# Vision transformer block with causal attention and a routed mixture of experts

A Trainium2 kernel in raw Bass, and a series of changes to it. Each change is traced through the code, then its result is given.

Five engine streams run in one block, and explicit semaphores order every transfer of data between them. The first phase walks 22 groups of up to three images; each `turn` overlaps the embedding of one group, the attention of the group before it, and the output projection, shared expert and routing of the group before that. Routed rows are scattered by indirect DMA into `slots` in DRAM, and the residual rows are stored into `acc[0]`. The second phase walks 64 experts with four `xrow` buffers and two copies of the later buffers, and Pool adds each expert's rows into `acc[0]` or `acc[1]` with an accumulating indirect DMA. At the end the vector engine sums the two accumulators for the output.

## The inputs

The reference program's inputs, by name, type and shape:

~~~text
x: float32 [64, 3, 96, 96]
L0_tok_W: float32 [256, 768]
L0_tok_b: float32 [256]
L0_tok_cls_token: float32 [1, 1, 256]
L0_tok_pos_embedding: float32 [1, 37, 256]
L0_attn_Wq: float32 [256, 256]
L0_attn_Wk: float32 [256, 256]
L0_attn_Wv: float32 [256, 256]
L0_attn_Wo: float32 [256, 256]
L0_attn_bo: float32 [256]
L0_ffn_router_w: float32 [64, 256]
L0_ffn_w_gate: float32 [64, 256, 192]
L0_ffn_w_up: float32 [64, 256, 192]
L0_ffn_w_down: float32 [64, 192, 256]
L0_ffn_ws_gate_up: float32 [256, 384]
L0_ffn_ws_down: float32 [192, 256]
~~~

## The kernel

This version passes the check below. Parts that the changes do not touch are left out, as marked.

~~~python
from contextlib import ExitStack
import concourse.bass as bass
from concourse import mybir
F32 = mybir.dt.float32
BF16 = mybir.dt.bfloat16
U32 = mybir.dt.uint32
I32 = mybir.dt.int32
ALU = mybir.AluOpType
ACT = mybir.ActivationFunctionType
AX = mybir.AxisListType.X
P = 128
BANK = 512
IMAGES, CH, SIDE, PATCH = 64, 3, 96, 16
PS = SIDE // PATCH
NP = PS * PS
S = NP + 1
D = 256
KD = D // P
H, HD = 16, 16
GI = 3
R = GI * S
GROUPS = -(-IMAGES // GI)
T = IMAGES * S
HC = H // KD
PH = 3
PC = -(-H // PH)
VW = HD + 1
E, TOPK, F, CAP = 64, 8, 192, 128
FC, FP = 2, F // 2
SLOTS = E * CAP
ROW = D + E + 1
NEG = -1e30
EPS = 1e-5
PAIR_ROWS = 2 * GI * CH * PS
PT_C = 2 * GI * S
HALF = 2
XCH = CH * HALF
RING = 16
EW = 2 * KD * F + FC * D
# ... lines 40 to 46 left out
        self.rows = self.images * S
def vit_kernel(nc, x, W, b, cls, pos, Wq, Wk, Wv, Wo, bo, router_w, w_gate, w_up, w_down, ws_gate_up, ws_down, out):
    ctx = ExitStack()
    with ctx:
        def sb(name, shape, dt=F32):
            return ctx.enter_context(nc.sbuf_tensor(name, shape, dt))
        def sem(name):
            return ctx.enter_context(nc.semaphore(name))
        slots = nc.dram_tensor("slots", [SLOTS, ROW], F32, kind="Internal").ap()
        acc = [nc.dram_tensor(f"acc{i}", [T + P, D], F32, kind="Internal").ap() for i in range(2)]
        ident = sb("ident", [P, P])
        before = sb("before", [P, R], BF16)
        ones = sb("ones", [P, R], BF16)
        headmask = sb("headmask", [P, HC])
        third = sb("third", [P, PC, PH])
        tri = sb("tri", [P, GI, S])
        causal = sb("causal", [P, S])
        posb = sb("posb", [P, D])
        posadd = sb("posadd", [P, D])
        bo_sb = sb("bo_sb", [P, D])
        base = sb("base", [P, E])
        halfneg = sb("halfneg", [P, 1])
        spare = sb("spare", [P, 1])
        empty = sb("empty", [P, ROW])
        wraw = sb("wraw", [P, KD, CH * PATCH * PATCH])
        rraw = sb("rraw", [E, D])
        wT = sb("wT", [P, XCH, D])
        wqk = sb("wqk", [P, KD, 2 * D])
        wv = sb("wv", [P, KD, D])
        wo = sb("wo", [P, KD, D])
        rT = sb("rT", [P, KD, E])
        wsgu = sb("wsgu", [P, KD, 2 * F])
        wsd = sb("wsd", [FP, FC, D])
        xraw = sb("xraw", [PAIR_ROWS, PATCH * SIDE])
        xw = sb("xw", [PAIR_ROWS, PS, PATCH * PATCH])
        pT = sb("pT", [P, XCH, PT_C])
        h = [sb(f"h{u}", [P, D]) for u in range(2)]
        hb = [sb(f"hb{u}", [P, D]) for u in range(2)]
        st1 = sb("st1", [P, 6])
        mv1 = sb("mv1", [P, 2])
        ve1 = sb("ve1", [P, 1])
        rs1 = sb("rs1", [P, 1])
        xn = sb("xn", [P, D])
        xnT = sb("xnT", [P, KD, GI, PH, S])
        qz = sb("qz", [P, KD, GI, R])
# ... lines 92 to 135 left out
        ps = ctx.enter_context(nc.psum_tensor("ps", [P, 8, BANK], F32))
# ... lines 137 to 139 left out
        small_landed = sem("small_landed")
        consts_made = sem("consts_made")
        zeros_made = sem("zeros_made")
        masks_made = sem("masks_made")
# ... lines 144 to 204 left out
        top2_ready = sem("top2_ready")
        idx_ready = sem("idx_ready")
        scattered = [sem(f"scattered{u}") for u in range(2)]
        gu_done = sem("gu_done")
        tanh_ready = sem("tanh_ready")
        g1_ready = sem("g1_ready")
        hs_ready = sem("hs_ready")
        down_done = sem("down_done")
        res_ready = sem("res_ready")
        res_stored = [sem(f"res_stored{u}") for u in range(2)]
        ew_landed = [sem(f"ew_landed{u}") for u in range(2)]
        row_landed = [sem(f"row_landed{c}") for c in range(4)]
        row_turned = sem("row_turned")
        xT_ready = sem("xT_ready")
        e_gu_done = sem("e_gu_done")
        silu_ready = sem("silu_ready")
        hh_ready = sem("hh_ready")
        hh_turned = sem("hh_turned")
        hT_ready = sem("hT_ready")
        e_down_done = sem("e_down_done")
        ysc_ready = sem("ysc_ready")
        added = [sem(f"added{u}") for u in range(2)]
        waits_carried = sem("waits_carried")
        out_ready = sem("out_ready")
        out_stored = sem("out_stored")
        block = ctx.enter_context(nc.Block())
        CONSTS = 19
        SMALL = 16 * (2 * GI + 2)
        WEIGHTS = 16 * 10
        PAIRS = GROUPS // 2
        EPAIRS = E // 2
        def x_pair(pair, images):
            rows = images * CH * PS
            src = x.rearrange("n c (r i) w -> (n c r) (i w)", i=PATCH)
            return xraw[0:rows, :], src[bass.ds(pair * PAIR_ROWS, rows), :]
        MAIN = T // P
        OUT_PARTS = [(P, r, 6) for r in range(0, MAIN, 6)] + [(T - MAIN * P, MAIN, 1)]
        sums_landed = [sem(f"sums_landed{n}") for n in range(len(OUT_PARTS))]
        flat = ew[:, :, :].rearrange("p a b -> p (a b)")
        def out_tile(k, n):
            parts, at, rows = OUT_PARTS[n]
            lo = (k * (MAIN + 1) + at) * D
            return flat[0:parts, lo:lo + rows * D]
        def out_rows(dram, n):
            parts, at, rows = OUT_PARTS[n]
            if at == MAIN:
                return dram[MAIN * P:T, :]
            return dram[0:MAIN * P, :].rearrange("(p r) d -> p r d", p=P)[:, at:at + rows, :].rearrange("p r d -> p (r d)")
        @block.sync
        def _(sp):
# ... lines 255 to 269 left out
            def load_x(pair, images=2 * GI):
                sp.wait_ge(x_sorted, pair)
                sp.dma_start(*x_pair(pair, images)).then_inc(x_landed, 16)
# ... lines 273 to 279 left out
            def store_res(g):
                sp.wait_ge(res_ready, g.q + 1)
                sp.dma_start(acc[0][bass.ds(g.q * R, g.rows), :], res[g.u][0:g.rows, :]).then_inc(res_stored[g.u], 16)
# ... lines 283 to 285 left out
            store_res(Group(0, 0))
            with sp.Fori(1, 4) as j:
                for u in range(2):
                    pair = 2 * j + u
# ... lines 290 to 293 left out
                    store_res(Group(pair, -2))
            for pair in range(RING // 2, PAIRS):
                load_x(pair, min(2 * GI, IMAGES - 2 * GI * pair))
                store_res(Group(0, 2 * pair - 3))
                store_res(Group(0, 2 * pair - 2))
            for q in range(2 * PAIRS - 3, GROUPS):
                store_res(Group(0, q))
            sp.wait_ge(slots_cleared, 48)
            for u in range(2):
                sp.wait_ge(scattered[u], 16 * TOPK * PAIRS)
            def load_row(e, c):
                sp.dma_start(xrow[c][:, :], slots[bass.ds(e * CAP, CAP), :]).then_inc(row_landed[c], 16)
# ... lines 306 to 308 left out
            def more_experts(m, n):
                sp.wait_ge(e_down_done, 4 * m + 2 * n + 2)
                sp.wait_ge(ew_landed[n], 48 * (m + RING // 4))
                load_experts(2 * m + n + RING // 2, n, (4 * m + 2 * n) % RING)
            def next_rows(m, cs):
                for c in cs:
                    sp.wait_ge(added[c % 2], 16 * (2 * m + c // 2 + 1))
                    load_row(4 * m + 4 + c, c)
            with sp.Fori(0, (E - RING) // 4) as m:
                for n in range(2):
                    next_rows(m, (2 * n, 2 * n + 1))
                    more_experts(m, n)
            with sp.Fori((E - RING) // 4, E // 4 - 1) as m:
                next_rows(m, range(4))
            for u in range(2):
                sp.wait_ge(added[u], 16 * E // 2)
                sp.wait_ge(res_stored[u], 16 * PAIRS)
            for n, (parts, at, rows) in enumerate(OUT_PARTS):
                for k in range(2):
# ... lines 328 to 333 left out
        def _(pool):
            made = [0]
            def step(ins):
                made[0] += 1
                ins.then_inc(consts_made, 1)
            def done():
                pool.wait_ge(consts_made, made[0])
            step(pool.memset(ident[:, :], 0.0))
            step(pool.memset(ones[:, :], 1.0))
# ... lines 343 to 345 left out
            step(pool.memset(tri[:, :, :], 0.0))
            step(pool.memset(halfneg[:, :], -0.5))
            step(pool.memset(empty[:, :], 0.0))
            step(pool.iota(base[:, :], [[-CAP, E]], base=SLOTS, channel_multiplier=0,
# ... lines 350 to 357 left out
            step(pool.affine_select(out=headmask[:, :], in_=headmask[:, :], compare_op=ALU.is_ge, fill=0.0, base=0,
                                    pattern=[[-HD, HC]], channel_multiplier=1))
            step(pool.affine_select(out=third[:, :, :], in_=third[:, :, :], compare_op=ALU.is_ge, fill=0.0, base=0,
                                    pattern=[[0, PC], [-S, PH]], channel_multiplier=1))
            step(pool.affine_select(out=tri[:, :, :], in_=tri[:, :, :], compare_op=ALU.is_ge, fill=NEG, base=0,
                                    pattern=[[-S, GI], [-1, S]], channel_multiplier=1))
            step(pool.iota(empty[:, ROW - 1:ROW].bitcast(I32), [[0, 1]], base=T, channel_multiplier=1))
            done()
            step(pool.affine_select(out=headmask[:, :], in_=headmask[:, :], compare_op=ALU.is_ge, fill=0.0,
                                    base=HD - 1, pattern=[[HD, HC]], channel_multiplier=-1))
            step(pool.affine_select(out=third[:, :, :], in_=third[:, :, :], compare_op=ALU.is_ge, fill=0.0,
                                    base=S - 1, pattern=[[0, PC], [S, PH]], channel_multiplier=-1))
            assert made[0] == CONSTS
            def rstd(g, ve, rs, var_ready, ready):
                pool.wait_ge(var_ready, g.q + 1)
                pool.tensor_tensor(rs[0:g.rows, :], ve[0:g.rows, :], halfneg[0:g.rows, :], ALU.pow).then_inc(ready, 1)
            def add_bo(g):
                pool.wait_ge(h_ready, g.q + 1)
                if not (isinstance(g.q, int) and g.q < 2):
                    pool.wait_ge(h2_ready, g.q - 1)
                pool.tensor_tensor(hb[g.u][0:g.rows, :], h[g.u][0:g.rows, :], bo_sb[0:g.rows, :],
                                   ALU.add).then_inc(hb_ready, 1)
            def constant_wait():
                pool.wait_ge(consts_made, CONSTS)
            def scatter(g):
                constant_wait()
                pool.wait_ge(row_ready, g.q + 1)
                pool.wait_ge(idx_ready, g.q + 1)
                for k in range(TOPK):
                    pool.indirect_dma_start(
                        slots, bass.IndirectOffsetOnAxis(ap=idx[g.u][0:g.rows, k:k + 1], axis=0),
                        xs[g.u][0:g.rows, :], None, bounds_check=SLOTS - 1, oob_is_err=False,
                    ).then_inc(scattered[g.u], 16)
            def turn(b, c):
                here = 2 * b + c
                known = isinstance(here, int)
                if not known or 0 <= here - 1 < GROUPS:
                    rstd(Group(b, c - 1), ve2, rs2, ln2_var, ln2_rstd)
                if not known or here + 1 < GROUPS:
                    g = Group(b, c + 1)
                    rstd(g, ve1, rs1, ln1_var, ln1_rstd)
                    add_bo(g)
                if not known or 0 <= here - 2 < GROUPS:
                    if known and here == 2:
                        pool.wait_ge(slots_cleared, 48)
                    scatter(Group(b, c - 2))
            pool.wait_ge(small_landed, SMALL)
            for i in range(-1, 3):
                turn(0, i)
            with pool.Fori(1, PAIRS - 2) as b:
                turn(b, 1)
                turn(b, 2)
            for i in range(GROUPS - 3, GROUPS + 2):
                turn(0, i)
            def add(e, u, c):
                pool.wait_ge(ysc_ready, e + 1)
                if not isinstance(e, int) or e >= 2:
                    pool.wait_ge(added[u], 8 * (e - u))
                if not isinstance(e, int) or e >= 1:
                    pool.wait_ge(waits_carried, e)
                pool.tensor_tensor(spare[:, :], halfneg[:, :], halfneg[:, :], ALU.add).then_inc(waits_carried, 1)
                pool.indirect_dma_start(
                    acc[u], bass.IndirectOffsetOnAxis(ap=xrow[c][:, ROW - 1:ROW].bitcast(U32), axis=0),
                    ysc[u][:, :], None, compute_op=ALU.add,
                ).then_inc(added[u], 16)
            for u in range(2):
                pool.wait_ge(res_stored[u], 16 * PAIRS)
            for c in range(4):
                add(c, c % 2, c)
            with pool.Fori(1, E // 4) as m:
                for c in range(4):
                    add(4 * m + c, c % 2, c)
        @block.scalar
        def _(act):
            act.wait_ge(consts_made, CONSTS)
            act.wait_ge(x_landed, 16)
            act.dma_start(slots.rearrange("(e p) c -> p e c", p=P),
                          empty[:, :].unsqueeze(1).broadcast_to([P, E, ROW])).then_inc(slots_cleared, 16)
            act.dma_start(acc[1].rearrange("(a p) c -> p a c", p=FP),
                          empty[0:FP, 0:D].unsqueeze(1).broadcast_to([FP, (T + P) // FP, D])).then_inc(slots_cleared, 16)
            act.dma_start(acc[0][T:T + P, :], empty[:, 0:D]).then_inc(slots_cleared, 16)
            for n in range(4):
                act.wait_ge(wT_turned, n + 1)
# ... lines 441 to 446 left out
            def sort_x(pair, images):
                rows = images * CH * PS
                act.wait_ge(x_landed, 16 * (pair + 1))
                if not (isinstance(pair, int) and pair == 0):
                    act.wait_ge(patches_turned, 4 * pair)
                nc.scalar.activation(xw[0:rows, :, :].rearrange("p w (i j) -> p w i j", i=PATCH),
                                     xraw[0:rows, :].rearrange("p (i w j) -> p w i j", i=PATCH, w=PS),
                                     ACT.Copy).then_inc(x_sorted, 1)
# ... lines 455 to 490 left out
            def copy_cxT(g):
                act.wait_ge(cx_turned, g.q + 1)
                if not (isinstance(g.q, int) and g.q == 0):
                    act.wait_ge(wo_done, g.q)
                nc.scalar.activation(cxT[:, :, 0:g.rows], ps[:, 1, 0:KD * R].rearrange("p (k r) -> p k r", k=KD)[:, :, 0:g.rows],
                                     ACT.Copy).then_inc(cxT_ready, 1)
            def copy_xn2T(g):
                act.wait_ge(xn2_turned, g.q + 1)
                if not (isinstance(g.q, int) and g.q == 0):
                    act.wait_ge(gu_done, g.q)
                nc.scalar.activation(xn2T[:, :, 0:g.rows], ps[:, 1, 0:KD * R].rearrange("p (k r) -> p k r", k=KD)[:, :, 0:g.rows],
                                     ACT.Copy).then_inc(xn2T_ready, 1)
# ... lines 503 to 517 left out
            def route_exp(g):
                act.wait_ge(shifted_ready, g.q + 1)
                if not (isinstance(g.q, int) and g.q == 0):
                    act.wait_ge(em_ready, g.q)
                nc.scalar.activation(ex[0:g.rows, :], shifted[0:g.rows, :], ACT.Exp).then_inc(ex_ready, 1)
            def shared_tanh(g):
                act.wait_ge(gu_done, g.q + 1)
                if not (isinstance(g.q, int) and g.q == 0):
                    act.wait_ge(g1_ready, g.q)
                nc.scalar.activation(th[:, :, 0:g.rows], ps[0:FP, 0, 0:2 * R].rearrange("p (k r) -> p k r", k=2)[:, :, 0:g.rows],
                                     ACT.Tanh, scale=0.5).then_inc(tanh_ready, 1)
            def turn(b, c):
                here = 2 * b + c
                known = isinstance(here, int)
                front = not known or here + 1 < GROUPS
                mid = not known or 0 <= here < GROUPS
                back = not known or 0 <= here - 1 < GROUPS
                pair = b + (c + 1) // 2
                images = 2 * GI
                if isinstance(pair, int):
                    images = min(images, IMAGES - 2 * GI * pair)
                turning = c % 2 == 1 and images > 0 and front
                if turning:
                    copy_patches(pair, 0, images)
                if mid:
                    copy_q(Group(b, c))
                if back:
                    copy_cxT(Group(b, c - 1))
                if turning:
                    for n in range(1, 4):
                        copy_patches(pair, n, images)
                if back:
                    copy_xn2T(Group(b, c - 1))
                if mid:
                    exp_probs(Group(b, c))
                if back:
                    shared_tanh(Group(b, c - 1))
                    route_exp(Group(b, c - 1))
                if mid:
                    copy_probT(Group(b, c))
                if front:
                    copy_xnT(Group(b, c + 1))
                if c % 2 == 0 and (not known or 2 * pair + 2 < GROUPS):
                    sort_x(pair + 1, 2 * GI if not known else min(2 * GI, IMAGES - 2 * GI * (pair + 1)))
            act.wait_ge(masks_made, 4)
            sort_x(0, 2 * GI)
            turn(0, -1)
            turn(0, 0)
            with act.Fori(0, PAIRS - 2) as b:
                turn(b, 1)
                turn(b, 2)
            for i in range(GROUPS - 3, GROUPS + 1):
                turn(0, i)
            def copy_xT(e, u):
                act.wait_ge(row_turned, e + 1)
                if not isinstance(e, int) or e >= 2:
                    act.wait_ge(e_gu_done, e - 1)
                nc.scalar.activation(xT[u][:, :, :].rearrange("p k r -> p (k r)"), ps[:, 2 + u, 0:KD * P],
                                     ACT.Copy).then_inc(xT_ready, 1)
            def silu(e, u):
                act.wait_ge(e_gu_done, e + 1)
                if not isinstance(e, int) or e >= 2:
                    act.wait_ge(hh_ready, e - 1)
                nc.scalar.activation(sg[u][:, :], ps[:, u, 0:F], ACT.Silu).then_inc(silu_ready, 1)
            def copy_hT(e, u):
                act.wait_ge(hh_turned, e + 1)
                if not isinstance(e, int) or e >= 2:
                    act.wait_ge(e_down_done, e - 1)
                nc.scalar.activation(hT[u][:, :, :].rearrange("p k r -> p (k r)"), ps[0:FP, 4 + u, 0:FC * P],
                                     ACT.Copy).then_inc(hT_ready, 1)
            def expert(e, u, more=True):
                silu(e, u)
                if more:
                    copy_xT(e + 1, 1 - u)
                copy_hT(e, u)
            copy_xT(0, 0)
            expert(0, 0)
            expert(1, 1)
            with act.Fori(1, E // 2 - 1) as m:
                expert(2 * m, 0)
                expert(2 * m + 1, 1)
# ... lines 599 to 601 left out
        def _(pe):
            pe.wait_ge(consts_made, CONSTS)
            pe.wait_ge(w_landed, WEIGHTS)
            pe.wait_ge(small_landed, SMALL)
# ... lines 606 to 641 left out
            def turn_two(g, src, done):
                for k in range(KD):
                    ins = nc.tensor.transpose(ps[:, 1, k * R:k * R + g.rows], src[0:g.rows, k * P:(k + 1) * P],
                                              ident[0:g.rows, 0:g.rows])
                ins.then_inc(done, 1)
# ... lines 647 to 692 left out
            def context(g):
                pe.wait_ge(probT_ready, g.q + 1)
                pe.wait_ge(masked, g.q + 1)
                for c in range(PC):
                    rows = min(PH * S, H * S - c * PH * S)
                    wide = PH * VW
                    ins = nc.tensor.matmul(
                        ps[0:g.rows, 5 + c // 3, 0:GI * 3 * wide].rearrange("p (i c w) -> p i c w", i=GI, c=3)[
                            :, 0:g.images, c % 3, :],
                        probT[0:rows, c, 0:g.rows],
                        vz[0:rows, 0:g.images, c * PH:(c + 1) * PH, :].rearrange("p i h d -> p i (h d)"),
                        start=True, stop=True)
                ins.then_inc(pv_done, 1)
# ... lines 706 to 720 left out
            def turn_xn2(g):
                pe.wait_ge(xn2_ready, g.q + 1)
                pe.wait_ge(cxT_ready, g.q + 1)
                turn_two(g, xs[g.u], xn2_turned)
# ... lines 725 to 749 left out
            def places(g):
                pe.wait_ge(chosen_ready, g.q + 1)
                pe.wait_ge(earlier_ready, g.q + 1)
                pe.wait_ge(logits_ready, g.q + 1)
                nc.tensor.matmul(ps[0:g.rows, 4, 0:E], before[0:g.rows, 0:g.rows], chosen[g.u][0:g.rows, :],
                                 start=True, stop=False)
                nc.tensor.matmul(ps[0:g.rows, 4, 0:E], ones[0:R, 0:g.rows], earlier[g.u][0:R, :],
                                 start=False, stop=True).then_inc(places_done, 1)
            def turn(b, c):
                here = 2 * b + c
                known = isinstance(here, int)
                front = not known or here + 1 < GROUPS
                mid = not known or 0 <= here < GROUPS
                back = not known or 0 <= here - 1 < GROUPS
                pair = b + (c + 1) // 2
                images = 2 * GI
                if isinstance(pair, int):
                    images = min(images, IMAGES - 2 * GI * pair)
                turning = c % 2 == 1 and images > 0 and front
                if turning:
                    turn_patches(pair, 0, images)
                if mid:
                    project_qk(Group(b, c))
                if back:
                    turn_cx(Group(b, c - 1))
                if turning:
                    turn_patches(pair, 1, images)
                if mid:
                    project_v(Group(b, c))
                if turning:
                    turn_patches(pair, 2, images)
                if back:
                    project_o(Group(b, c - 1))
                if mid:
                    scores(Group(b, c), 0)
                if turning:
                    turn_patches(pair, 3, images)
                if mid:
                    scores(Group(b, c), 1)
                if back:
                    turn_xn2(Group(b, c - 1))
                if front:
                    embed(Group(b, c + 1))
                if back:
                    route(Group(b, c - 1))
                    shared_up(Group(b, c - 1))
                if mid:
                    turn_probs(Group(b, c))
                if front:
                    turn_xn(Group(b, c + 1))
                if back:
                    shared_down(Group(b, c - 1))
                    places(Group(b, c - 1))
                if mid:
                    context(Group(b, c))
            turn(0, -1)
            turn(0, 0)
            with pe.Fori(0, PAIRS - 2) as b:
                turn(b, 1)
                turn(b, 2)
            for i in range(GROUPS - 3, GROUPS + 1):
                turn(0, i)
            pe.wait_ge(res_ready, GROUPS)
            pe.wait_ge(room_ready, GROUPS)
            def turn_rows(e, c, lap):
                pe.wait_ge(row_landed[c], 16 * (lap + 1))
                if not isinstance(e, int) or e >= 2:
                    pe.wait_ge(xT_ready, e - 1)
                for k in range(KD):
                    ins = nc.tensor.transpose(ps[:, 2 + c % 2, k * P:(k + 1) * P], xrow[c][:, k:D:KD], ident[:, :])
                ins.then_inc(row_turned, 1)
            def gate_up(e, c, lap, slot):
                u = c % 2
                pe.wait_ge(xT_ready, e + 1)
                pe.wait_ge(ew_landed[c // 2], 48 * (lap + 1))
                if not isinstance(e, int) or e >= 2:
                    pe.wait_ge(hh_ready, e - 1)
                w = ew[:, slot, 0:2 * KD * F].rearrange("p (m k f) -> p m k f", m=2, k=KD)
                for k in range(KD):
                    ins = nc.tensor.matmul(ps[:, u, 0:2 * F], xT[u][:, k, :], w[:, :, k, :],
                                           start=(k == 0), stop=(k == KD - 1))
                ins.then_inc(e_gu_done, 1)
            def turn_hidden(e, u):
                pe.wait_ge(hh_ready, e + 1)
                if not isinstance(e, int) or e >= 2:
                    pe.wait_ge(hT_ready, e - 1)
                for k in range(FC):
                    ins = nc.tensor.transpose(ps[0:FP, 4 + u, k * P:(k + 1) * P], hh[u][:, k:F:FC], ident[:, :])
                ins.then_inc(hh_turned, 1)
            def down(e, u, slot):
                pe.wait_ge(hT_ready, e + 1)
                if not isinstance(e, int) or e >= 2:
                    pe.wait_ge(ysc_ready, e - 1)
                for k in range(FC):
# ... lines 844 to 857 left out
            experts(0, first=True)
            with pe.Fori(1, E // 4 - 1) as m:
                experts(m)
            experts(E // 4 - 1, last=True)
            down(E - 1, 1, (E - 1) % RING)
        @block.vector
        def _(dve):
            V = nc.vector
            V.memset(qz[:, :, :, :], 0.0).then_inc(zeros_made, 1)
            V.memset(vz[:, :, :, :], 0.0).then_inc(zeros_made, 1)
            V.memset(pT[:, :, :], 0.0).then_inc(zeros_made, 1)
            V.memset(earlier[0][:, :], 0.0).then_inc(earlier_ready, 1)
            dve.wait_ge(consts_made, CONSTS)
            dve.wait_ge(zeros_made, 3)
            for i in range(GI):
                V.tensor_copy(vz[:, i, :, HD], third[0:R, :, :].rearrange("p c r -> p (c r)")).then_inc(masks_made, 1)
            V.tensor_scalar(causal[:, :], tri[:, 0, :], third[:, 0, 0:1], None, ALU.mult).then_inc(dve_const, 1)
            for i in range(1, GI):
                dve.wait_ge(dve_const, i)
                V.scalar_tensor_tensor(out=causal[:, :], in0=tri[:, i, :], scalar=third[:, 0, i:i + 1],
                                       in1=causal[:, :], op0=ALU.mult, op1=ALU.add).then_inc(dve_const, 1)
            dve.wait_ge(small_landed, SMALL)
            dve.wait_ge(w_landed, WEIGHTS)
            V.tensor_tensor(posb[0:R, :], posb[0:R, :], posadd[0:R, :], ALU.add).then_inc(masks_made, 1)
            dve.wait_ge(masks_made, 4)
            dve.wait_ge(dve_const, GI)
            def at(g, t):
                return t[0:g.rows]
            def constant_wait():
                dve.wait_ge(consts_made, CONSTS)
            def norm(g, src, st, mv, ve, stats, mean, var):
                V.bn_stats(st[0:g.rows, :], src).then_inc(stats, 1)
                constant_wait()
                dve.wait_ge(stats, g.q + 1)
                V.bn_aggr(mv[0:g.rows, :], st[0:g.rows, :]).then_inc(mean, 1)
                dve.wait_ge(mean, g.q + 1)
                V.tensor_scalar(ve[0:g.rows, :], mv[0:g.rows, 1:2], EPS, None, ALU.add).then_inc(var, 1)
            def tokens(g):
                r = g.rows
                dve.wait_ge(embedded, g.q + 1)
                if not (isinstance(g.q, int) and g.q < 2):
                    dve.wait_ge(hb_ready, g.q - 1)
                V.tensor_tensor(h[g.u][0:r, :], ps[0:r, 7, 0:D], posb[0:r, :], ALU.add).then_inc(h_ready, 1)
                dve.wait_ge(h_ready, g.q + 1)
                norm(g, h[g.u][0:r, :], st1, mv1, ve1, ln1_stats, ln1_mean, ln1_var)
            def normed(g):
                r = g.rows
                dve.wait_ge(ln1_rstd, g.q + 1)
                if not (isinstance(g.q, int) and g.q == 0):
                    dve.wait_ge(xn_turned, g.q)
                V.tensor_scalar(xn[0:r, :], h[g.u][0:r, :], mv1[0:r, 0:1], rs1[0:r, 0:1], ALU.subtract,
                                ALU.mult).then_inc(xn_ready, 1)
            def copy_v(g):
                n = g.images
                dve.wait_ge(v_done, g.q + 1)
# ... lines 913 to 920 left out
            def softmax(g):
                r = g.rows
                dve.wait_ge(scores_done, g.q + 1)
                for c in range(KD):
                    ins = V.tensor_tensor(sm[0:r, c * HC:(c + 1) * HC, :],
                                          ps[0:r, 5 + c, 0:HC * S].rearrange("p (h s) -> p h s", h=HC),
                                          causal[0:r, :].unsqueeze(1).broadcast_to([r, HC, S]), ALU.add)
                ins.then_inc(masked, 1)
                dve.wait_ge(masked, g.q + 1)
# ... lines 930 to 935 left out
            def gather_context(g):
                r = g.rows
                dve.wait_ge(pv_done, g.q + 1)
                wide = PH * VW
                o = ps[0:r, 5:7, 0:3 * GI * wide].rearrange("p a (i w) -> p a i w", i=GI)
                s4 = ctxsum[0:r, :, :].rearrange("p (a w) d -> p a (w d)", a=2)
                V.tensor_scalar(s4, o[:, :, 0, :], third[0:r, 0, 0:1], None, ALU.mult).then_inc(sum_a, 1)
                for i in range(1, g.images):
                    dve.wait_ge((sum_a, sum_b)[i - 1], g.q + 1)
                    V.scalar_tensor_tensor(out=s4, in0=o[:, :, i, :], scalar=third[0:r, 0, i:i + 1], in1=s4,
                                           op0=ALU.mult, op1=ALU.add).then_inc((sum_b, sum_ready)[i - 1], 1)
                if g.images == 1:
                    dve.wait_ge(sum_a, g.q + 1)
                    V.tensor_copy(rden[0:r, 0:1], ctxsum[0:r, 0:1, 0]).then_inc(sum_ready, 1)
                dve.wait_ge(sum_ready, g.q + 1)
                V.reciprocal(rden[0:r, :], ctxsum[0:r, 0:H, HD]).then_inc(rden_ready, 1)
                dve.wait_ge(rden_ready, g.q + 1)
                if not (isinstance(g.q, int) and g.q == 0):
                    dve.wait_ge(cx_turned, g.q)
                V.tensor_tensor(cx[0:r, :, :], ctxsum[0:r, 0:H, 0:HD], rden[0:r, :].unsqueeze(2).broadcast_to([r, H, HD]),
                                ALU.mult).then_inc(cx_ready, 1)
            def residual(g):
                r = g.rows
                dve.wait_ge(wo_done, g.q + 1)
                dve.wait_ge(hb_ready, g.q + 1)
                V.tensor_tensor(h2[g.u][0:r, :], ps[0:r, 4, 0:D], hb[g.u][0:r, :], ALU.add).then_inc(h2_ready, 1)
                dve.wait_ge(h2_ready, g.q + 1)
                norm(g, h2[g.u][0:r, :], st2, mv2, ve2, ln2_stats, ln2_mean, ln2_var)
                if not (isinstance(g.q, int) and g.q < 2):
                    dve.wait_ge(scattered[g.u], 16 * TOPK * g.pair)
                ids = xs[g.u][:, ROW - 1:ROW].bitcast(I32)
                V.tensor_scalar(ids, ids, 2.0 * R, None, ALU.add)
                dve.wait_ge(ln2_rstd, g.q + 1)
                V.tensor_scalar(xs[g.u][0:r, 0:D], h2[g.u][0:r, :], mv2[0:r, 0:1], rs2[0:r, 0:1], ALU.subtract,
                                ALU.mult).then_inc(xn2_ready, 1)
            def choose(g):
                r = g.rows
                dve.wait_ge(router_done, g.q + 1)
                V.tensor_copy(lg[0:r, :], ps[0:r, 4, 0:E]).then_inc(logits_ready, 1)
                constant_wait()
                dve.wait_ge(logits_ready, g.q + 1)
                V.max(top[0:r, :], lg[0:r, :]).then_inc(top_ready, 1)
                constant_wait()
                dve.wait_ge(top_ready, g.q + 1)
                V.match_replace(cut[0:r, :], top[0:r, :], lg[0:r, :], NEG).then_inc(cut_ready, 1)
                if not (isinstance(g.q, int) and g.q == 0):
                    dve.wait_ge(ex_ready, g.q)
                V.tensor_scalar(shifted[0:r, :], lg[0:r, :], top[0:r, 0:1], None, ALU.subtract).then_inc(shifted_ready, 1)
                dve.wait_ge(cut_ready, g.q + 1)
                V.tensor_tensor(chosen[g.u][0:r, :], lg[0:r, :], cut[0:r, :], ALU.not_equal).then_inc(chosen_ready, 1)
                dve.wait_ge(chosen_ready, g.q + 1)
                if not (isinstance(g.q, int) and g.q == GROUPS - 1):
                    if not (isinstance(g.q, int) and g.q == 0):
                        dve.wait_ge(places_done, g.q)
                    V.tensor_tensor(earlier[1 - g.u][0:R, :], earlier[g.u][0:R, :], chosen[g.u][0:R, :],
                                    ALU.add).then_inc(earlier_ready, 1)
            def weigh(g):
                r = g.rows
                dve.wait_ge(ex_ready, g.q + 1)
                V.tensor_tensor_reduce(em[0:r, :], ex[0:r, :], chosen[g.u][0:r, :], 1.0, 0.0, ALU.mult, ALU.add,
                                       wsum[0:r, :]).then_inc(em_ready, 1)
                dve.wait_ge(em_ready, g.q + 1)
                V.reciprocal(wrec[0:r, :], wsum[0:r, :]).then_inc(wrec_ready, 1)
                dve.wait_ge(wrec_ready, g.q + 1)
                V.tensor_scalar(xs[g.u][0:r, D:D + E], em[0:r, :], wrec[0:r, 0:1], None, ALU.mult).then_inc(row_ready, 1)
            def place(g):
                r = g.rows
                dve.wait_ge(places_done, g.q + 1)
                V.tensor_tensor(room[0:r, :], base[0:r, :], ps[0:r, 4, 0:E], ALU.subtract)
                V.scalar_tensor_tensor(out=fits[0:r, :], in0=ps[0:r, 4, 0:E], scalar=float(CAP),
                                       in1=chosen[g.u][0:r, :], op0=ALU.is_lt, op1=ALU.mult).then_inc(room_ready, 1)
                dve.wait_ge(room_ready, g.q + 1)
                V.tensor_tensor(code[0:r, :], room[0:r, :], fits[0:r, :], ALU.mult).then_inc(code_ready, 1)
                constant_wait()
                dve.wait_ge(code_ready, g.q + 1)
                V.max(top2[0:r, :], code[0:r, :]).then_inc(top2_ready, 1)
                dve.wait_ge(top2_ready, g.q + 1)
                V.tensor_scalar(idx[g.u][0:r, :], top2[0:r, :], -1.0, float(SLOTS), ALU.mult, ALU.add).then_inc(idx_ready, 1)
            def shared_gate(g):
                r = g.rows
                gu = ps[0:FP, 0, 0:4 * R].rearrange("p (k r) -> p k r", k=4)
                dve.wait_ge(tanh_ready, g.q + 1)
                V.scalar_tensor_tensor(out=g1[:, :, 0:r], in0=th[:, :, 0:r], scalar=1.0, in1=gu[:, 0:2, 0:r],
                                       op0=ALU.add, op1=ALU.mult).then_inc(g1_ready, 1)
                dve.wait_ge(g1_ready, g.q + 1)
                if not (isinstance(g.q, int) and g.q == 0):
                    dve.wait_ge(down_done, g.q)
                V.scalar_tensor_tensor(out=hs[:, :, 0:r], in0=g1[:, :, 0:r], scalar=0.5, in1=gu[:, 2:4, 0:r],
                                       op0=ALU.mult, op1=ALU.mult).then_inc(hs_ready, 1)
            def shared_add(g):
                r = g.rows
                dve.wait_ge(down_done, g.q + 1)
                if not (isinstance(g.q, int) and g.q < 2):
                    dve.wait_ge(res_stored[g.u], 16 * g.pair)
                V.tensor_tensor(res[g.u][0:r, :], ps[0:r, 7, 0:D], h2[g.u][0:r, :], ALU.add).then_inc(res_ready, 1)
            def turn(b, c):
                here = 2 * b + c
                known = isinstance(here, int)
                front = not known or here + 1 < GROUPS
                mid = not known or 0 <= here < GROUPS
                back = not known or 0 <= here - 1 < GROUPS
                if mid:
                    copy_v(Group(b, c))
                if back:
                    residual(Group(b, c - 1))
                if mid:
                    softmax(Group(b, c))
                if front:
                    tokens(Group(b, c + 1))
                if back:
                    choose(Group(b, c - 1))
                if front:
                    normed(Group(b, c + 1))
                if back:
                    shared_gate(Group(b, c - 1))
                    weigh(Group(b, c - 1))
                    shared_add(Group(b, c - 1))
                    place(Group(b, c - 1))
                if mid:
                    gather_context(Group(b, c))
            turn(0, -1)
            turn(0, 0)
            with dve.Fori(0, PAIRS - 2) as b:
                turn(b, 1)
                turn(b, 2)
            for i in range(GROUPS - 3, GROUPS + 1):
                turn(0, i)
            def hidden(e, u):
                dve.wait_ge(silu_ready, e + 1)
                if not isinstance(e, int) or e >= 2:
                    dve.wait_ge(hh_turned, e - 1)
                V.tensor_tensor(hh[u][:, :], sg[u][:, :], ps[:, u, F:2 * F], ALU.mult).then_inc(hh_ready, 1)
            def weighed(e, u, c, lap):
                dve.wait_ge(e_down_done, e + 1)
                if not isinstance(e, int) or e >= 2:
                    dve.wait_ge(added[u], 8 * (e - u))
                V.tensor_scalar(ysc[u][:, :], ps[:, 6 + u, 0:D], xrow[c][:, bass.ds(D + e, 1)], None,
                                ALU.mult).then_inc(ysc_ready, 1)
            def experts(m, first=False):
                for c in range(4):
                    e = 4 * m + c
                    hidden(e, c % 2)
                    if not (first and c == 0):
                        weighed(e - 1, (c - 1) % 2, (c - 1) % 4, m)
            experts(0, first=True)
            with dve.Fori(1, E // 4) as m:
                experts(m)
            weighed(E - 1, 1, 3, E // 4 - 1)
            for n in range(len(OUT_PARTS)):
                dve.wait_ge(sums_landed[n], 32)
                V.tensor_tensor(out_tile(0, n), out_tile(0, n), out_tile(1, n), ALU.add).then_inc(out_ready, 1)
_INS = ['x', 'L0_tok_W', 'L0_tok_b', 'L0_tok_cls_token', 'L0_tok_pos_embedding', 'L0_attn_Wq', 'L0_attn_Wk',
        'L0_attn_Wv', 'L0_attn_Wo', 'L0_attn_bo', 'L0_ffn_router_w', 'L0_ffn_w_gate', 'L0_ffn_w_up',
        'L0_ffn_w_down', 'L0_ffn_ws_gate_up', 'L0_ffn_ws_down']
_OUTS = [((IMAGES, S, D), 'float32')]
def kernel(**inputs):
    import numpy as _np
    import concourse.bacc as _bacc
    from concourse import mybir as _mybir
    from concourse.bass_utils import run_bass_kernel_spmd as _run
    nc = _bacc.Bacc("TRN2", target_bir_lowering=False, num_devices=1)
    arrays, args = {}, []
    for name in _INS:
        a = _np.ascontiguousarray(inputs[name])
        arrays[f"in_{name}_dram"] = a
        args.append(nc.dram_tensor(f"in_{name}_dram", a.shape, _mybir.dt.from_np(a.dtype), kind="ExternalInput").ap())
    for i, (shape, dtype) in enumerate(_OUTS):
        dt = _mybir.dt.from_np(_np.dtype(dtype))
        args.append(nc.dram_tensor(f"out_{i}_dram", shape, dt, kind="ExternalOutput").ap())
# ... lines 1105 to 1109 left out
~~~

## The check

Each version is built for the chip and then run in the instruction-level simulator with its race detector on. The run must end, and the outputs must be finite and agree with the reference within bounds. A version can fail by a data race (a PSUM bank conflict among them), a semaphore race, a deadlock, NaN or inf, wrong values, a read of memory that it has not written, or a refusal by the build. The simulator fills memory that was never written with NaN and refuses most reads of bytes that still belong to an earlier tile.

## Change 1, to the kernel above

~~~diff
--- before.py
+++ after.py
@@ -66,7 +66,6 @@
         bo_sb = sb("bo_sb", [P, D])
         base = sb("base", [P, E])
         halfneg = sb("halfneg", [P, 1])
-        spare = sb("spare", [P, 1])
         empty = sb("empty", [P, ROW])
         wraw = sb("wraw", [P, KD, CH * PATCH * PATCH])
         rraw = sb("rraw", [E, D])
@@ -224,7 +223,6 @@
         e_down_done = sem("e_down_done")
         ysc_ready = sem("ysc_ready")
         added = [sem(f"added{u}") for u in range(2)]
-        waits_carried = sem("waits_carried")
         out_ready = sem("out_ready")
         out_stored = sem("out_stored")
         block = ctx.enter_context(nc.Block())
@@ -413,9 +411,6 @@
                 pool.wait_ge(ysc_ready, e + 1)
                 if not isinstance(e, int) or e >= 2:
                     pool.wait_ge(added[u], 8 * (e - u))
-                if not isinstance(e, int) or e >= 1:
-                    pool.wait_ge(waits_carried, e)
-                pool.tensor_tensor(spare[:, :], halfneg[:, :], halfneg[:, :], ALU.add).then_inc(waits_carried, 1)
                 pool.indirect_dma_start(
                     acc[u], bass.IndirectOffsetOnAxis(ap=xrow[c][:, ROW - 1:ROW].bitcast(U32), axis=0),
                     ysc[u][:, :], None, compute_op=ALU.add,
@@ -1006,7 +1001,6 @@
                                        in1=chosen[g.u][0:r, :], op0=ALU.is_lt, op1=ALU.mult).then_inc(room_ready, 1)
                 dve.wait_ge(room_ready, g.q + 1)
                 V.tensor_tensor(code[0:r, :], room[0:r, :], fits[0:r, :], ALU.mult).then_inc(code_ready, 1)
-                constant_wait()
                 dve.wait_ge(code_ready, g.q + 1)
                 V.max(top2[0:r, :], code[0:r, :]).then_inc(top2_ready, 1)
                 dve.wait_ge(top2_ready, g.q + 1)
~~~

The change deletes the `spare` buffer, the `waits_carried` semaphore and the Pool addition that stood before each indirect DMA in `add`, and removes one `constant_wait()` from `place`. Two things are to be checked: whether each accumulating DMA in `add` starts only after `ysc[u]` is written and the previous DMA into `acc[u]` has landed, and whether `V.max` in `place` reads `code` only after its write completes.

`weighed` writes `ysc[u]` and ends in `.then_inc(ysc_ready, 1)`, and the vector block calls it for experts 0 to 63 in order. So `pool.wait_ge(ysc_ready, e + 1)` passes only when expert e's product is written. Expert e has (e - u) / 2 predecessors on `acc[u]`, each adding 16 to `added[u]`; `pool.wait_ge(added[u], 8 * (e - u))` asks for that whole sum, and experts 0 and 1 have no predecessor. The Trainium skill's page "DMA: Bandwidth & Descriptors" asks an accumulating DMA to wait for the earlier DMA's semaphore, and that wait stays. The deleted addition read `halfneg` and wrote `spare`; `waits_carried` loses its wait and its increment together.

In `place` the write of `code` carries `.then_inc(code_ready, 1)`, once per group, and `dve.wait_ge(code_ready, g.q + 1)` still stands before `V.max(top2[0:r, :], code[0:r, :])`. The deleted call asked `consts_made` for 19, which the head of the vector block had already awaited. `V.max` therefore reads a finished `code`.

Verdict: it passes the check.

Result: the version passed the check.

## Change 2, on top of change 1

This one passes the check and is taken as given; a later change starts from it.

~~~diff
--- before.py
+++ after.py
@@ -878,11 +878,8 @@
             dve.wait_ge(dve_const, GI)
             def at(g, t):
                 return t[0:g.rows]
-            def constant_wait():
-                dve.wait_ge(consts_made, CONSTS)
             def norm(g, src, st, mv, ve, stats, mean, var):
                 V.bn_stats(st[0:g.rows, :], src).then_inc(stats, 1)
-                constant_wait()
                 dve.wait_ge(stats, g.q + 1)
                 V.bn_aggr(mv[0:g.rows, :], st[0:g.rows, :]).then_inc(mean, 1)
                 dve.wait_ge(mean, g.q + 1)
@@ -967,10 +964,8 @@
                 r = g.rows
                 dve.wait_ge(router_done, g.q + 1)
                 V.tensor_copy(lg[0:r, :], ps[0:r, 4, 0:E]).then_inc(logits_ready, 1)
-                constant_wait()
                 dve.wait_ge(logits_ready, g.q + 1)
                 V.max(top[0:r, :], lg[0:r, :]).then_inc(top_ready, 1)
-                constant_wait()
                 dve.wait_ge(top_ready, g.q + 1)
                 V.match_replace(cut[0:r, :], top[0:r, :], lg[0:r, :], NEG).then_inc(cut_ready, 1)
                 if not (isinstance(g.q, int) and g.q == 0):
~~~

## Change 3, on top of change 2

~~~diff
--- before.py
+++ after.py
@@ -375,10 +375,7 @@
                     pool.wait_ge(h2_ready, g.q - 1)
                 pool.tensor_tensor(hb[g.u][0:g.rows, :], h[g.u][0:g.rows, :], bo_sb[0:g.rows, :],
                                    ALU.add).then_inc(hb_ready, 1)
-            def constant_wait():
-                pool.wait_ge(consts_made, CONSTS)
             def scatter(g):
-                constant_wait()
                 pool.wait_ge(row_ready, g.q + 1)
                 pool.wait_ge(idx_ready, g.q + 1)
                 for k in range(TOPK):
~~~

The change removes the Pool block's `constant_wait` function and its call at the start of `scatter`. Two things are to be checked: whether `row_ready` and `idx_ready` order the indirect DMAs in `scatter` after every write of `xs` and `idx`, and whether each Pool-made constant that a later Pool instruction reads, such as `halfneg` in `rstd`, is complete without that wait.

`row_ready` rises at the end of `weigh`, and `idx_ready` at the end of `place`, once per group each. The earlier writes of `xs`, the id update and the normed row in `residual`, sit ahead of `choose` in the same strict FIFO vector queue, and `choose` waits on results of its own before `weigh` starts. `pool.wait_ge(row_ready, g.q + 1)` and `pool.wait_ge(idx_ready, g.q + 1)` therefore cover all that the 8 DMAs read. The vector block passed `dve.wait_ge(consts_made, CONSTS)` first, so both signals also stand behind all 19 Pool steps.

`halfneg` is filled by a `step` ahead of the last `done()`. Two steps follow that call, so it waited for 17 completions, and the memset is one of them. `rstd` also waits for `var_ready`, which the vector engine raises only after its own wait for 19. The first `rstd`, for group 0, runs in `turn(0, -1)`, while the first `scatter` runs in `turn(0, 2)`, so the deleted wait never protected it. `halfneg` is complete at each read.

Verdict: it passes the check.

Result: the version passed the check.

## Change 4, on top of change 1

~~~diff
--- before.py
+++ after.py
@@ -66,6 +66,7 @@
         bo_sb = sb("bo_sb", [P, D])
         base = sb("base", [P, E])
         halfneg = sb("halfneg", [P, 1])
+        spare = sb("spare", [P, 1])
         empty = sb("empty", [P, ROW])
         wraw = sb("wraw", [P, KD, CH * PATCH * PATCH])
         rraw = sb("rraw", [E, D])
@@ -223,6 +224,7 @@
         e_down_done = sem("e_down_done")
         ysc_ready = sem("ysc_ready")
         added = [sem(f"added{u}") for u in range(2)]
+        waits_carried = sem("waits_carried")
         out_ready = sem("out_ready")
         out_stored = sem("out_stored")
         block = ctx.enter_context(nc.Block())
@@ -411,6 +413,7 @@
                 pool.wait_ge(ysc_ready, e + 1)
                 if not isinstance(e, int) or e >= 2:
                     pool.wait_ge(added[u], 8 * (e - u))
+                pool.tensor_tensor(spare[:, :], halfneg[:, :], halfneg[:, :], ALU.add)
                 pool.indirect_dma_start(
                     acc[u], bass.IndirectOffsetOnAxis(ap=xrow[c][:, ROW - 1:ROW].bitcast(U32), axis=0),
                     ysc[u][:, :], None, compute_op=ALU.add,
@@ -797,9 +800,9 @@
                     places(Group(b, c - 1))
                 if mid:
                     context(Group(b, c))
-            turn(0, -1)
-            turn(0, 0)
-            with pe.Fori(0, PAIRS - 2) as b:
+            for i in range(-1, 3):
+                turn(0, i)
+            with pe.Fori(1, PAIRS - 2) as b:
                 turn(b, 1)
                 turn(b, 2)
             for i in range(GROUPS - 3, GROUPS + 1):
@@ -1001,6 +1004,7 @@
                                        in1=chosen[g.u][0:r, :], op0=ALU.is_lt, op1=ALU.mult).then_inc(room_ready, 1)
                 dve.wait_ge(room_ready, g.q + 1)
                 V.tensor_tensor(code[0:r, :], room[0:r, :], fits[0:r, :], ALU.mult).then_inc(code_ready, 1)
+                constant_wait()
                 dve.wait_ge(code_ready, g.q + 1)
                 V.max(top2[0:r, :], code[0:r, :]).then_inc(top2_ready, 1)
                 dve.wait_ge(top2_ready, g.q + 1)
@@ -1047,9 +1051,9 @@
                     place(Group(b, c - 1))
                 if mid:
                     gather_context(Group(b, c))
-            turn(0, -1)
-            turn(0, 0)
-            with dve.Fori(0, PAIRS - 2) as b:
+            for i in range(-1, 3):
+                turn(0, i)
+            with dve.Fori(1, PAIRS - 2) as b:
                 turn(b, 1)
                 turn(b, 2)
             for i in range(GROUPS - 3, GROUPS + 1):
~~~

The change restores `spare`, an unused `waits_carried`, a Pool addition into `spare` without a semaphore in `add`, and `constant_wait()` in `place`, and unrolls the first iteration of the tensor and vector group loops. Two things are to be checked: whether the unrolled turns keep every group's order and waits, and whether successive writes of `spare` are ordered against each other.

Both blocks now run `turn(0, -1)` to `turn(0, 2)`, then b from 1 to 8, then 19 to 22, so `here` takes each value from -1 to 22 once, in order. With b an integer, `residual` and `shared_add` skip waits on `scattered` and `res_stored` at pair 0, and `choose` skips `ex_ready` and `places_done` for group 0; all those targets are 0. The turns hold.

The addition into `spare` has no `.then_inc`. `add(0, 0, 0)` issues it once `ysc_ready` is 1, and `add(1, 1, 1)` once it is 2. The wait on `added[u]` starts at e = 2, and `weighed` for expert 1 waits only for `e_down_done` at 2, so no signal reports the first write's end. The Trainium skill's "GPSIMD Engine Reference" says consecutive Pool instructions are no barrier between the cores. A chip would not be harmed, since each core rewrites its own 16 partitions with -1.0, but the detector sees two unordered writes of `spare`.

Verdict: it fails with a data race.

Result: the version failed with a data race.

~~~text
RaceCondition: Single-core race (core 0)
WRITE(spare) without proper synchronization with prior op WRITE(spare) which is Pool instruction #267, but this WRITE is only synchronized with Pool instructions through #250.
Prior Instruction I-771 :  PL TensorTensor wait:S[ysc_ready]>=1 out=[dt.float32@spare_set:[[1, 128], [1, 1]]] in=[dt.float32@halfneg_set:[[1, 128], [1, 1]], dt.float32@halfneg_set:[[1, 128], [1, 1]]] op=AluOpType.add 
Current Instruction I-776 :  PL TensorTensor wait:S[ysc_ready]>=2 out=[dt.float32@spare_set:[[1, 128], [1, 1]]] in=[dt.float32@halfneg_set:[[1, 128], [1, 1]], dt.float32@halfneg_set:[[1, 128], [1, 1]]] op=AluOpType.add 
~~~
